# A change to a kernel

A Trainium2 kernel in raw Bass. Each change is traced through the code before it is run; then its result is given, and at the end why.

## The inputs

From the reference program:

~~~python
kernel_name = 'mk_adj_resnorm_d1_adj_r2_b730fe'
_drawn_inputs = setup_inputs
def setup_inputs(seed: int=0):
    np.random.seed(seed)
    _w = jnp.asarray
    def _rec_inputs():
        import jax
        import jax.numpy as jnp
        _gk = jax.random.key(seed)
        x = -0.001003 + 1 * jax.random.normal(jax.random.fold_in(_gk, 1), (8192, 128), jnp.float32)
        _w = (1.0 + jnp.arange(8192, dtype=jnp.float32)) ** (-0.5)
        _w = _w / _w.mean()
        _pij = jnp.clip(0.000488281 * _w[:, None] * _w[None, :], 0.0, 1.0)
        _a = jax.random.uniform(jax.random.fold_in(_gk, 2), (8192, 8192)) < _pij
        _af = _a.astype(jnp.float32)
        _af = _af * jax.random.uniform(jax.random.fold_in(_gk, 3), (8192, 8192), jnp.float32, 0.05, 0.999999)
        adj = _af
        return (x, adj)
    x, adj = _rec_inputs()
    def _L0_gnn_setup():
        import jax, jax.numpy as jnp
        import numpy as np
        N = 3072
        HID = 128
        T = 350
        DENSITY = 0.05
        key = jax.random.key(seed)
        k1, k2, k3, k4, k5, k6 = jax.random.split(key, 6)
        h = jax.random.normal(k1, (N, HID), dtype=jnp.float32)
        a = jax.random.uniform(k2, (N, N), dtype=jnp.float32)
        mask = jax.random.uniform(k3, (N, N)) < DENSITY
        adj = jnp.where(mask, a, 0.0)
        simlar = jax.random.normal(k4, (N, N), dtype=jnp.float32)
        s = 1.0 / np.sqrt(HID)
        W_proj = jax.random.uniform(k5, (HID, HID), minval=-s, maxval=s, dtype=jnp.float32)
        b_proj = jnp.zeros((HID,), dtype=jnp.float32)
        W_gcn = jax.random.uniform(k6, (HID, HID), minval=-s, maxval=s, dtype=jnp.float32)
        b_gcn = jnp.zeros((HID,), dtype=jnp.float32)
        return {'h': h, 'adj': adj, 'simlar': simlar, 'W_proj': W_proj, 'b_proj': b_proj, 'W_gcn': W_gcn, 'b_gcn': b_gcn}
    _L0_gnn_all = _L0_gnn_setup()
    _L0_gnn_in = {k: v for k, v in _L0_gnn_all.items() if k in ('W_proj', 'b_proj', 'W_gcn', 'b_gcn')}
    del _L0_gnn_all
    return {'x': x, 'adj': adj, 'L0_gnn_W_proj': _L0_gnn_in['W_proj'], 'L0_gnn_b_proj': _L0_gnn_in['b_proj'], 'L0_gnn_W_gcn': _L0_gnn_in['W_gcn'], 'L0_gnn_b_gcn': _L0_gnn_in['b_gcn']}
def setup_inputs(seed=0):
    import zlib
    import numpy as np
    out = dict(_drawn_inputs(seed))
    spreads = {'L0_gnn_b_proj': (0.0, 0.1), 'L0_gnn_b_gcn': (0.0, 0.1)}
    factors = {}
    for name, (base, spread) in spreads.items():
        noise = np.random.default_rng([zlib.crc32(name.encode()), seed]).standard_normal(out[name].shape)
        drawn = base * np.exp(spread * noise) if base else spread * noise
        out[name] = jnp.asarray(drawn.astype(out[name].dtype))
    for name, factor in factors.items():
        out[name] = (out[name] * factor).astype(out[name].dtype)
    return out
~~~

## The kernel

This version passes the check below.

~~~python
from contextlib import ExitStack
import concourse.bass as bass
import concourse.mybir as mybir
from concourse.alu_op_type import AluOpType as ALU
F32 = mybir.dt.float32
BF16 = mybir.dt.bfloat16
I32 = mybir.dt.int32
ACT = mybir.ActivationFunctionType
AX = mybir.AxisListType
TOP = 350
EPS = 1e-5
D = 128
GROUP = 512
TILES = GROUP // D
CHUNK = 1024
QUARTER = CHUNK // 4
WIDE = 2 * CHUNK
RUN = WIDE // 4
BLOCKS = CHUNK // D
STRIPS = GROUP // 32
FEW = STRIPS // TILES
HALF = GROUP // 2
A_RING = 3
T_RING = 4
SYNC_ROWS = 1
FOLD_ROWS = 4
FOLDS = 128 // FOLD_ROWS
PRE_BEHIND, G_BEHIND = 2, 7
LARGEST = 3.4028234663852886e38
FIRST_TANH = 17
G_EARLY = 13
LEAD = 2
WARM = 10
STEP_BITS = 30
def build(nc, x, adj, w_proj, b_proj, w_gcn, b_gcn, eye, same_row, same_fold, fold, out):
    N = x.shape[0]
    GROUPS = N // GROUP
    CHUNKS = N // CHUNK
    WIDES = N // WIDE
    ROW_TILES = N // D
    ALL = GROUPS * CHUNKS
    ALL_WIDE = GROUPS * WIDES
    LAST = ALL - CHUNKS
    RELU_AT, TURN_AT, FINISH_AT = CHUNKS // 4 + 1, CHUNKS // 2, 3 * CHUNKS // 4
    X_STEPS = N // GROUP
    COUNTS = (GROUPS - 1) * WIDES
    by_fold = [not (n % WIDES == WIDES - 1) for n in range(COUNTS)]
    fold_index = [by_fold[:n].count(True) for n in range(COUNTS + 1)]
    BY_ACT = 2 * (COUNTS - fold_index[COUNTS])
    PER_TWO = 2 * by_fold[:2 * WIDES].count(False)
    PAIRS = (GROUPS - 1) // 2
    assert BY_ACT > PAIRS * PER_TWO
    assert CHUNKS % 4 == 0 and GROUPS >= 4
    ctx = ExitStack()
    with ctx:
        def sb(name, shape, dt=F32):
            return ctx.enter_context(nc.sbuf_tensor(name, shape, dt))
        def sem(name):
            return ctx.enter_context(nc.semaphore(name))
        a_tiles = sb("a_tiles", [D, A_RING, STRIPS, RUN])
        t_tiles = sb("t_tiles", [D, T_RING, BLOCKS * GROUP])
        g_sb = sb("g_sb", [D, CHUNKS, BLOCKS, D])
        junk_sb = sb("junk", [D, (STRIPS - FEW) * QUARTER // 2])
        junk = junk_sb[:, :].bitcast(BF16).rearrange("p (i n) -> p i n", n=QUARTER)
        x_sb = sb("x_sb", [D, GROUP])
        feat = sb("feat", [D, GROUP])
        y_sb = sb("y_sb", [D, GROUP])
        o_sb = sb("o_sb", [D, GROUP])
        eye_sb = sb("eye_sb", [D, D])
        fold_sb = sb("fold_sb", [D, FOLDS])
        fold_bf = sb("fold_bf", [D, FOLDS], BF16)
        bp_sb = sb("bp_sb", [D, 1])
        bg_sb = sb("bg_sb", [D, 1])
        stats = sb("stats", [D, TILES, 6])
        mean = sb("mean", [D, TILES])
        diff = sb("diff", [D, TILES])
        m2 = sb("m2", [D, TILES])
        var_eps = sb("var_eps", [D, TILES])
        rstd = sb("rstd", [D, TILES])
        minus_half = sb("minus_half", [D, TILES])
        a_count = sb("a_count", [D, CHUNKS, 2])
        f_count = sb("f_count", [D, COUNTS])
        s_count = sb("s_count", [D, BY_ACT])
        bound = sb("bound", [D, 2 + GROUPS - 1 + PAIRS + 1])
        bound_max = sb("bound_max", [D, 3])
        bound_all = sb("bound_all", [1, 3])
        over_i = sb("over_i", [1, 1], I32)
        x_all = g_sb[:, :, :, :].rearrange("p (w u) b d -> p w (u b) d", u=2)
        wp_sb = junk_sb[:, 0:D]
        wg_sb = junk_sb[:, D:2 * D]
        x_t = (feat, y_sb, o_sb, x_sb)
        same_row_sb, same_fold_sb = t_tiles[:, 0, 0:D], t_tiles[:, 0, D:2 * D]
        h2_t = t_tiles[:, T_RING - 1, :].rearrange("p (s m q r) -> p s m q r", s=2, q=4, r=32)
        acc = ctx.enter_context(nc.psum_tensor("acc", [D, 2, GROUP], F32))
        work = ctx.enter_context(nc.psum_tensor("work", [D, 6, GROUP], F32))
        last_acc = (acc[:, (GROUPS - 1) % 2, 0:HALF], work[:, 5, 0:HALF])
        late_banks = (work[:, 4, :], acc[:, 1, :], work[:, 5, :], work[:, 3, :])
        def g_bank(m):
            return acc[:, m % 2, :] if m < X_STEPS - 4 else late_banks[m - X_STEPS + 4]
        warm_set = sem("warm_set")
        eye_loaded = sem("eye_loaded")
        proj_loaded = sem("proj_loaded")
        gcn_loaded = sem("gcn_loaded")
        consts_loaded = sem("consts_loaded")
        same_loaded = sem("same_loaded")
        x_first_loaded = [sem(f"x_first_loaded{q}") for q in range(4)]
        x_wide_loaded = [sem(f"x_wide_loaded{w}") for w in range(1, WIDES)]
        xt_ready = sem("xt_ready")
        xt_copied = sem("xt_copied")
        pre_ready = sem("pre_ready")
        h2_ready = sem("h2_ready")
        g_ready = sem("g_ready")
        g_copied = sem("g_copied")
        half_set = sem("half_set")
        a_half_loaded = [sem(f"a_half_loaded{s}") for s in range(A_RING)]
        a_loaded = [sem(f"a_loaded{s}") for s in range(A_RING)]
        x_loaded = sem("x_loaded")
        cut_ready = sem("cut_ready")
        squared_v = sem("squared_v")
        squared_s = sem("squared_s")
        turned = sem("turned")
        filtered = sem("filtered")
        used = sem("used")
        a_counted = sem("a_counted")
        folded = sem("folded")
        s_counted = sem("s_counted")
        counts_clear = sem("counts_clear")
        f_counted = sem("f_counted")
        fold_ready = sem("fold_ready")
        feat_ready = sem("feat_ready")
        feat_turned = sem("feat_turned")
        y_ready = sem("y_ready")
        stats_ready = sem("stats_ready")
        mv_ready = sem("mv_ready")
        norm_step = sem("norm_step")
        o_ready = sem("o_ready")
        o_stored = sem("o_stored")
        bound_mm = sem("bound_mm")
        bound_step = sem("bound_step")
        bound_turned = sem("bound_turned")
        flag_ready = sem("flag_ready")
        e_loaded = sem("e_loaded")
        e_squared = sem("e_squared")
        e_filtered = sem("e_filtered")
        e_step = sem("e_step")
        e_kept = sem("e_kept")
        e_turned = sem("e_turned")
        e_copied = sem("e_copied")
        e_acc = sem("e_acc")
        e_y = sem("e_y")
        e_mv = sem("e_mv")
        e_pool = sem("e_pool")
        e_out = sem("e_out")
        e_stored = sem("e_stored")
        block = ctx.enter_context(nc.Block())
        out_rows = out.rearrange("(g t p) d -> g p t d", p=D, t=TILES)
        x_rows = x.rearrange("(g t p) d -> g p t d", p=D, t=TILES)
        e_a, e_b = (a_tiles[:, n, :, :].rearrange("p s n -> p (s n)") for n in range(2))
        e_f = t_tiles[:, 0:2, :].rearrange("p s n -> p (s n)")[:, 0:N]
        def wait_slot(engine, n):
            done = n - A_RING + 1
            if done <= COUNTS and by_fold[done - 1]:
                engine.wait_ge(folded, fold_index[done])
            elif done <= COUNTS:
                engine.wait_ge(s_counted, 2 * (done - fold_index[done]))
            else:
                engine.wait_ge(a_counted, 4 * (done - COUNTS))
            engine.wait_ge(turned, 2 * done)
        def wait_landed(engine, n):
            later = n // A_RING
            engine.wait_ge(a_loaded[n % A_RING], 256 + 64 * (4 - SYNC_ROWS) * later)
            if later:
                engine.wait_ge(a_half_loaded[n % A_RING], 64 * SYNC_ROWS * later)
        def slot_pieces(n, rows):
            g, w = divmod(n, WIDES)
            strips = adj[(GROUPS - 1 - g) * GROUP:(GROUPS - g) * GROUP, :].rearrange("(i c) n -> c i n", c=32)
            return [(a_tiles[32 * q + j:32 * q + 32:4, n % A_RING, :, :],
                     strips[j::4, :, w * WIDE + q * RUN:w * WIDE + (q + 1) * RUN]) for j in rows for q in (0, 2, 1, 3)]
        def a_chunk(k):
            low = k % 2 * QUARTER
            return a_tiles[:, k // 2 % A_RING, :, low:low + QUARTER]
        on_vector = [k % 2 == 0 if k < LAST else k < ALL - 1 and k % 4 != 3 for k in range(ALL)]
        def squares_of_kind(k):
            return on_vector[:k + 1].count(on_vector[k])
        def wait_squared(engine, k):
            engine.wait_ge(squared_v if on_vector[k] else squared_s, squares_of_kind(k))
        EXACT_STEPS = 2 + 6 * STEP_BITS + 11
        search_i = sb("search_i", [D, 4], I32)
        thr_i, cand_i, bit_i, ok_i = (search_i[:, n:n + 1] for n in range(4))
        kept_count = sb("kept_count", [D, 2])
        cnt, need = kept_count[:, 0:1], kept_count[:, 1:2]
        def exact_rows(dve, V, moments):
            with dve.Fori(0, ROW_TILES) as t:
                base = t * EXACT_STEPS
                thr_f, cand_f = thr_i[:, :].bitcast(F32), cand_i[:, :].bitcast(F32)
                dve.wait_ge(e_loaded, 48 * t + 48)
                V.scalar_tensor_tensor(e_b, e_a, 0.0, e_a, ALU.max, ALU.mult).then_inc(e_squared, 1)
                dve.wait_ge(e_filtered, t + 1)
                V.memset(thr_i[:, :], 0).then_inc(e_step, 1)
                V.memset(bit_i[:, :], 1 << (STEP_BITS - 1)).then_inc(e_step, 1)
                with dve.Fori(0, STEP_BITS) as b:
                    at = base + 2 + 6 * b
                    dve.wait_ge(e_step, at)
                    V.tensor_tensor(cand_i[:, :], thr_i[:, :], bit_i[:, :], ALU.bitwise_or).then_inc(e_step, 1)
                    dve.wait_ge(e_step, at + 1)
                    V.tensor_scalar(e_f, e_a, cand_f, None, ALU.is_ge, ALU.add, accum_out=cnt[:, :]).then_inc(e_step, 1)
                    dve.wait_ge(e_step, at + 2)
                    V.tensor_scalar(ok_i[:, :], cnt[:, :], float(TOP), -1.0, ALU.is_ge, ALU.mult).then_inc(e_step, 1)
                    dve.wait_ge(e_step, at + 3)
                    V.tensor_tensor(ok_i[:, :], ok_i[:, :], bit_i[:, :], ALU.bitwise_and).then_inc(e_step, 1)
                    dve.wait_ge(e_step, at + 4)
                    V.tensor_tensor(thr_i[:, :], thr_i[:, :], ok_i[:, :], ALU.bitwise_or).then_inc(e_step, 1)
                    V.tensor_single_scalar(bit_i[:, :], bit_i[:, :], 1, ALU.logical_shift_right).then_inc(e_step, 1)
                at = base + 2 + 6 * STEP_BITS
                dve.wait_ge(e_step, at)
                V.tensor_scalar(e_f, e_a, thr_f, None, ALU.is_gt, ALU.add, accum_out=cnt[:, :]).then_inc(e_step, 1)
                dve.wait_ge(e_step, at + 1)
                V.tensor_scalar(need[:, :], cnt[:, :], -1.0, float(TOP), ALU.mult, ALU.add).then_inc(e_step, 1)
                V.tensor_scalar(e_f, e_a, thr_f, None, ALU.is_equal).then_inc(e_step, 1)
                dve.wait_ge(e_step, at + 3)
                V.tensor_tensor_scan(e_b, e_f, e_f, 0.0, ALU.add, ALU.max).then_inc(e_step, 1)
                dve.wait_ge(e_step, at + 4)
                V.scalar_tensor_tensor(e_f, e_b, need[:, :], e_f, ALU.is_le, ALU.mult).then_inc(e_step, 1)
                dve.wait_ge(e_step, at + 5)
                V.scalar_tensor_tensor(e_b, e_a, thr_f, e_f, ALU.is_gt, ALU.add).then_inc(e_step, 1)
                dve.wait_ge(e_step, at + 6)
                for c in range(CHUNKS):
                    w, u = divmod(c, 2)
                    to = e_f[:, c * CHUNK:(c + 1) * CHUNK].rearrange("p (b q r) -> p q b r", q=4, r=32)
                    kept, mask = (e[:, w * WIDE:(w + 1) * WIDE].rearrange("p (q u b r) -> p u q b r", q=4, u=2, r=32)[:, u]
                                  for e in (e_a, e_b))
                    ins = V.tensor_tensor(to, kept, mask, ALU.mult)
                ins.then_inc(e_kept, 1)
                for n in range(ROW_TILES // 4):
                    m = t * (ROW_TILES // 4) + n
                    dve.wait_ge(e_turned, m + 1)
                    if n == 0:
                        dve.wait_ge(e_kept, t + 1)
                    V.tensor_copy(e_b[:, n * GROUP:(n + 1) * GROUP], work[:, n % 2, :]).then_inc(e_copied, 1)
                dve.wait_ge(e_acc, t + 1)
                V.tensor_tensor(feat[:, 0:D], acc[:, 0, 0:D], x_sb[:, D:2 * D], ALU.add).then_inc(e_y, 1)
                dve.wait_ge(e_y, 2 * t + 1)
                V.scalar_tensor_tensor(y_sb[:, 0:D], feat[:, 0:D], 0.0, x_sb[:, 0:D], ALU.max, ALU.add)\
                    .then_inc(e_y, 1)
                dve.wait_ge(e_y, 2 * t + 2)
                V.bn_stats(stats[:, 0, :], y_sb[:, 0:D]).then_inc(e_step, 1)
                moments(e_step, at + 7, slice(0, 1), e_mv)
        @block.sync
        def _(sp):
            for q in range(4):
                at = q * GROUP
                sp.dma_start(x_all[:, 0, q * TILES:(q + 1) * TILES, :],
                             x[at:at + GROUP, :].rearrange("(p t) d -> p t d", t=TILES)).then_inc(x_first_loaded[q], 16)
            for w in range(1, WIDES):
                sp.dma_start(x_all[:, w, :, :].rearrange("p (a t) d -> p a (t d)", t=TILES),
                             x[w * WIDE:(w + 1) * WIDE, :].rearrange("(a p t) d -> p a (t d)", p=D, t=TILES))\
                    .then_inc(x_wide_loaded[w - 1], 16)
            for dst, src in ((bg_sb[:, :], b_gcn.rearrange("(d a) -> d a", a=1)), (fold_sb[:, :], fold)):
                sp.dma_start(dst, src).then_inc(consts_loaded, 16)
            sp.wait_ge(pre_ready, X_STEPS)
            def rows_in_and_out(g):
                if g >= 1:
                    sp.wait_ge(y_ready, g + 2)
                sp.dma_start(x_sb[:, :].rearrange("p (t d) -> p t d", t=TILES), x_rows[GROUPS - 1 - g])\
                    .then_inc(x_loaded, 16)
                if g >= 1:
                    sp.wait_ge(o_ready, g)
                    sp.dma_start(out_rows[GROUPS - g], o_sb[:, :].rearrange("p (t d) -> p t d", t=TILES))\
                        .then_inc(o_stored, 16)
            for n in range(A_RING, ALL_WIDE):
                wait_slot(sp, n)
                for dst, src in slot_pieces(n, range(4 - SYNC_ROWS, 4)):
                    sp.dma_start(dst, src).then_inc(a_half_loaded[n % A_RING], 16)
                g, w = divmod(n, WIDES)
                if w == WIDES // 2 and g >= 1:
                    rows_in_and_out(g - 1)
            sp.wait_ge(used, T_RING + ALL - 3)
            for dst, src in ((same_row_sb, same_row), (same_fold_sb, same_fold)):
                sp.dma_start(dst, src).then_inc(same_loaded, 16)
            rows_in_and_out(GROUPS - 1)
            for half in range(2):
                sp.wait_ge(o_ready, GROUPS + half)
                tiles = slice(2 * half, 2 * half + 2)
                sp.dma_start(out_rows[0, :, tiles, :], o_sb[:, half * HALF:(half + 1) * HALF]
                             .rearrange("p (t d) -> p t d", t=2)).then_inc(o_stored, 16)
            sp.wait_ge(flag_ready, 1)
            over = sp.value_load(over_i[0:1, 0:1])
            with sp.If(over > 0):
                adj_tiles = adj.rearrange("(t p) n -> t p n", p=D)
                x_tiles = x.rearrange("(t p) d -> t p d", p=D)
                with sp.Fori(0, ROW_TILES) as t:
                    sp.wait_ge(e_out, t + 1)
                    sp.dma_start(e_a, adj_tiles[bass.ds(t, 1)].rearrange("a p n -> (a p) n")).then_inc(e_loaded, 16)
                    sp.dma_start(x_sb[:, 0:D], x_tiles[bass.ds(t, 1)].rearrange("a p n -> (a p) n"))\
                        .then_inc(e_loaded, 16)
                    sp.dma_start(x_sb[:, D:2 * D], b_gcn.rearrange("(a d) -> a d", a=1).broadcast_to([D, D]))\
                        .then_inc(e_loaded, 16)
        @block.vector
        def _(dve):
            V = nc.vector
            def finish(g):
                dve.wait_ge(feat_turned, g + 2)
                dve.wait_ge(x_loaded, 16 * (g + 1))
                if g >= 1:
                    dve.wait_ge(o_ready, g)
                V.tensor_tensor(y_sb[:, :], acc[:, g % 2, :], x_sb[:, :], ALU.add).then_inc(y_ready, 1)
                dve.wait_ge(y_ready, g + 3)
                if g >= 1:
                    dve.wait_ge(mv_ready, g)
                for t in range(TILES):
                    V.bn_stats(stats[:, t, :], y_sb[:, t * D:(t + 1) * D]).then_inc(stats_ready, 1)
                moments(stats_ready, (TILES + 4) * g + TILES, slice(0, TILES), mv_ready)
            def moments(step, at, tiles, done):
                half = stats[:, tiles, :]
                dve.wait_ge(step, at)
                V.tensor_tensor(mean[:, tiles], half[:, :, 1], half[:, :, 4], ALU.add).then_inc(step, 1)
                V.tensor_tensor(diff[:, tiles], half[:, :, 1], half[:, :, 4], ALU.subtract).then_inc(step, 1)
                V.tensor_tensor(m2[:, tiles], half[:, :, 2], half[:, :, 5], ALU.add).then_inc(step, 1)
                dve.wait_ge(step, at + 3)
                V.tensor_scalar(mean[:, tiles], mean[:, tiles], 0.5, None, ALU.mult)
                V.scalar_tensor_tensor(diff[:, tiles], diff[:, tiles], 0.25, diff[:, tiles], ALU.mult, ALU.mult)
                V.tensor_scalar(m2[:, tiles], m2[:, tiles], 1.0 / D, EPS, ALU.mult, ALU.add).then_inc(step, 1)
                dve.wait_ge(step, at + 4)
                V.tensor_tensor(var_eps[:, tiles], m2[:, tiles], diff[:, tiles], ALU.add).then_inc(done, 1)
            def square(k):
                a = a_chunk(k)
                wait_landed(dve, k // 2)
                V.scalar_tensor_tensor(a, a, 0.0, a, ALU.max, ALU.mult).then_inc(squared_v, 1)
            def turn(k):
                wait_squared(dve, k)
                dve.wait_ge(used, k + 1)
                if k == T_RING - 1:
                    dve.wait_ge(g_ready, X_STEPS)
                V.transpose(t_tiles[:, k % T_RING, :].rearrange("p (b i r) -> p i b r", i=STRIPS, r=32),
                            a_chunk(k).rearrange("p i (b r) -> p i b r", r=32)).then_inc(turned, 1)
            V.memset(t_tiles[:, T_RING - 1, 0:GROUP // 2], 0.0).then_inc(warm_set, 1)
            V.memset(f_count[:, :], 0.0).then_inc(counts_clear, 1)
            dve.sem_inc(y_ready, 2)
            for k in range(ALL):
                g, c = divmod(k, CHUNKS)
                if on_vector[k]:
                    square(k)
                if k == 0:
                    turn(0)
                    dve.wait_ge(consts_loaded, 32)
                    V.tensor_copy(fold_bf[:, :], fold_sb[:, :]).then_inc(fold_ready, 1)
                elif k >= LAST:
                    turn(k - 1)
                elif k % 2 == 0:
                    turn(k - 1)
                    turn(k)
                if c == FINISH_AT and 1 <= g < GROUPS - 1:
                    finish(g - 1)
            turn(ALL - 1)
            finish(GROUPS - 2)
            STEPS = (TILES + 4) * (GROUPS - 1)
            def add_half(half):
                dve.wait_ge(feat_turned, GROUPS + 1 + half)
                cols = slice(half * HALF, (half + 1) * HALF)
                V.tensor_tensor(y_sb[:, cols], work[:, 2 + half, cols], x_sb[:, cols], ALU.add).then_inc(y_ready, 1)
                dve.wait_ge(y_ready, GROUPS + 2 + half)
                for t in range(2 * half, 2 * half + 2):
                    V.bn_stats(stats[:, t, :], y_sb[:, t * D:(t + 1) * D]).then_inc(stats_ready, 1)
                moments(stats_ready, STEPS + 6 * half + 2, slice(2 * half, 2 * half + 2), mv_ready)
            def scale_half(half):
                dve.wait_ge(norm_step, 2 * GROUPS - 1 + half)
                for t in range(2 * half, 2 * half + 2):
                    ins = V.tensor_scalar(o_sb[:, t * D:(t + 1) * D], y_sb[:, t * D:(t + 1) * D], mean[:, t:t + 1],
                                          rstd[:, t:t + 1], ALU.subtract, ALU.mult)
                ins.then_inc(o_ready, 1)
            dve.wait_ge(x_loaded, 16 * GROUPS)
            dve.wait_ge(o_ready, GROUPS - 1)
            dve.wait_ge(mv_ready, GROUPS - 1)
            dve.wait_ge(bound_mm, 3)
            V.tensor_reduce(bound[:, 0:2], work[:, 4, 0:CHUNKS * 2].rearrange("p (c t) -> p t c", t=2),
                            AX.X, ALU.add).then_inc(bound_step, 1)
            V.tensor_reduce(bound[:, 2:GROUPS + 1], work[:, 4, D:D + COUNTS].rearrange("p (g c) -> p g c", c=WIDES),
                            AX.X, ALU.add).then_inc(bound_step, 1)
            paired = 2 * D + PAIRS * PER_TWO
            V.tensor_reduce(bound[:, GROUPS + 1:GROUPS + 1 + PAIRS], work[:, 4, 2 * D:paired]
                            .rearrange("p (g c) -> p g c", c=PER_TWO), AX.X, ALU.add).then_inc(bound_step, 1)
            V.tensor_reduce(bound[:, GROUPS + 1 + PAIRS:], work[:, 4, paired:2 * D + BY_ACT], AX.X, ALU.add)\
                .then_inc(bound_step, 1)
            dve.wait_ge(bound_step, 4)
            for t, cols in enumerate((slice(0, 2), slice(2, GROUPS + 1), slice(GROUPS + 1, GROUPS + 2 + PAIRS))):
                V.tensor_reduce(bound_max[:, t:t + 1], bound[:, cols], AX.X, ALU.max).then_inc(bound_step, 1)
            add_half(0)
            dve.wait_ge(bound_turned, 3)
            V.tensor_reduce(bound_all[:, :], work[0:1, 0, 0:3 * D].rearrange("p (t d) -> p t d", t=3), AX.X, ALU.max)\
                .then_inc(bound_step, 1)
            dve.wait_ge(bound_step, 8)
            V.tensor_tensor(bound_all[:, 1:2], bound_all[:, 1:2], bound_all[:, 2:3], ALU.add).then_inc(bound_step, 1)
            dve.wait_ge(bound_step, 9)
            V.tensor_tensor(bound_all[:, 0:1], bound_all[:, 0:1], bound_all[:, 1:2], ALU.max).then_inc(bound_step, 1)
            dve.wait_ge(bound_step, 10)
            V.tensor_scalar(over_i[:, :], bound_all[:, 0:1], TOP + 0.5, None, ALU.is_gt).then_inc(flag_ready, 1)
            add_half(1)
            dve.wait_ge(o_stored, 16 * (GROUPS - 1))
            scale_half(0)
            scale_half(1)
            dve.wait_ge(flag_ready, 1)
            over = dve.value_load(over_i[0:1, 0:1])
            with dve.If(over > 0):
                dve.wait_ge(o_ready, GROUPS + 1)
                exact_rows(dve, V, moments)
        @block.scalar
        def _(act):
            S = nc.scalar
            act.dma_start(eye_sb[:, :], eye).then_inc(eye_loaded, 16)
            act.dma_start(wp_sb[:, :], w_proj).then_inc(proj_loaded, 16)
            act.dma_start(bp_sb[:, :], b_proj.rearrange("(d a) -> d a", a=1)).then_inc(proj_loaded, 16)
            act.dma_start(wg_sb[:, :], w_gcn).then_inc(gcn_loaded, 16)
            act.sem_inc(f_counted, 4)
            def square(k):
                act.wait_ge(cut_ready, squares_of_kind(k))
                S.activation(a_chunk(k), a_chunk(k), ACT.Square).then_inc(squared_s, 1)
            def count_last_group(k):
                c = k - LAST
                wait_squared(act, k)
                for part, strips in enumerate((slice(0, FEW), slice(FEW, STRIPS))):
                    if c + part >= 1:
                        act.wait_ge(a_counted, 2 * c + part)
                    S.activation(junk[:, 0:strips.stop - strips.start, :], a_chunk(k)[:, strips, :], ACT.Sign,
                                 accum_out=a_count[:, c, part:part + 1]).then_inc(a_counted, 1)
            def count_turned(k):
                at = 2 * (k // 2 - fold_index[k // 2]) + k % 2
                act.wait_ge(turned, k + 1)
                S.activation(a_chunk(k), a_chunk(k), ACT.Sign, accum_out=s_count[:, at:at + 1]).then_inc(s_counted, 1)
            def count_folded(n):
                act.wait_ge(folded, fold_index[n] + 1)
                sums = work[:, fold_index[n] % 4, :]
                S.activation(sums, sums, ACT.Sign, accum_out=f_count[:, n:n + 1]).then_inc(f_counted, 1)
            def filter(k):
                act.wait_ge(turned, k + 1)
                t = t_tiles[:, k % T_RING, :]
                S.activation(t, t, ACT.Tanh).then_inc(filtered, 1)
            def relu(g):
                act.wait_ge(used, T_RING + CHUNKS * (g + 1))
                act.wait_ge(feat_turned, g + 1)
                S.activation(feat[:, :], acc[:, g % 2, :], ACT.Relu, bias=bg_sb[:, :]).then_inc(feat_ready, 1)
            g_flat = g_sb[:, :, :, :].rearrange("p c b d -> p (c b d)")
            def copy_g(m):
                act.wait_ge(g_ready, m + 1)
                S.activation(g_flat[:, m * GROUP:(m + 1) * GROUP], g_bank(m), ACT.Copy).then_inc(g_copied, 1)
            for s in range(G_EARLY + G_BEHIND):
                if s < X_STEPS:
                    act.wait_ge(xt_ready, s + 1)
                    if s >= 4:
                        act.wait_ge(pre_ready, s - 3)
                    S.activation(x_t[s % 4][:, :].rearrange("d (p t) -> d p t", t=TILES),
                                 work[:, s % 3, :].rearrange("d (t p) -> d p t", t=TILES), ACT.Copy).then_inc(xt_copied, 1)
                m = s - PRE_BEHIND
                if 0 <= m < X_STEPS:
                    w, q = divmod(m, 4)
                    if m == 0:
                        act.wait_ge(proj_loaded, 32)
                    act.wait_ge(pre_ready, m + 1)
                    if w >= 2:
                        act.wait_ge(g_ready, 4 * (w - 1))
                    S.activation(h2_t[:, w % 2, :, q, :], work[:, 3 + m % 3, :].rearrange("p (m r) -> p m r", r=32),
                                 ACT.Tanh, bias=bp_sb[:, :]).then_inc(h2_ready, 1)
                if s >= G_BEHIND:
                    copy_g(s - G_BEHIND)
                if s == FIRST_TANH:
                    filter(0)
            square(1)
            for m in range(G_EARLY, X_STEPS):
                copy_g(m)
            act.wait_ge(consts_loaded, 32)
            act.wait_ge(counts_clear, 1)
            for k in range(ALL):
                g, c = divmod(k, CHUNKS)
                if LAST <= k:
                    if not on_vector[k]:
                        square(k)
                    if k < ALL - 1:
                        count_last_group(k)
                    if k == LAST + 1 and not by_fold[COUNTS - 1]:
                        count_turned(LAST - 1)
                    filter(k - 1)
                elif k % 2 == 1 and k >= 3:
                    filter(k - 2)
                    if not by_fold[k // 2 - 1]:
                        count_turned(k - 2)
                    square(k)
                    filter(k - 1)
                    if not by_fold[k // 2]:
                        count_turned(k - 1)
                if k % 2 == 1 and 3 <= k <= LAST + 1 and by_fold[(k - 3) // 2]:
                    count_folded((k - 3) // 2)
                if c == RELU_AT and g >= 1:
                    relu(g - 1)
            filter(ALL - 1)
            count_last_group(ALL - 1)
            act.wait_ge(feat_turned, GROUPS)
            for half in range(2):
                act.wait_ge(used, T_RING + ALL + half)
                cols = slice(half * HALF, (half + 1) * HALF)
                S.activation(feat[:, cols], last_acc[half], ACT.Relu, bias=bg_sb[:, :])\
                    .then_inc(feat_ready, 1)
            act.wait_ge(flag_ready, 1)
            over = act.value_load(over_i[0:1, 0:1])
            out_tiles = out.rearrange("(t p) d -> t p d", p=D)
            with act.If(over > 0):
                act.wait_ge(o_stored, 16 * (GROUPS + 1))
                with act.Fori(0, ROW_TILES) as t:
                    act.wait_ge(e_squared, t + 1)
                    S.activation(e_a, e_b, ACT.Tanh).then_inc(e_filtered, 1)
                    act.wait_ge(e_out, t + 2)
                    act.dma_start(out_tiles[bass.ds(t, 1)].rearrange("a p n -> (a p) n"), o_sb[:, 0:D])\
                        .then_inc(e_stored, 16)
                    act.wait_ge(e_stored, 16 * t + 16)
            act.wait_ge(o_stored, 16 * (GROUPS + 1))
        @block.tensor
        def _(pe):
            T = nc.tensor
            pe.sem_inc(used, T_RING)
            pe.sem_inc(feat_turned, 1)
            pe.wait_ge(warm_set, 1)
            clear = t_tiles[:, T_RING - 1, 0:GROUP // 2].bitcast(BF16)
            for n in range(WARM):
                T.matmul(work[:, 5, :], clear[:, 0:D], clear, start=True, stop=True)
            pe.wait_ge(eye_loaded, 16)
            def make_g(m):
                w, n = divmod(m, 4)
                pe.wait_ge(h2_ready, 4 * w + 4)
                if m == 0:
                    pe.wait_ge(gcn_loaded, 16)
                if 2 <= m < X_STEPS - 4:
                    pe.wait_ge(g_copied, m - 1)
                elif m == X_STEPS - 3:
                    pe.wait_ge(g_copied, m - 1)
                for b in range(TILES):
                    rows = h2_t[:, w % 2, n * TILES + b, :, :].rearrange("p q r -> p (q r)")
                    ins = T.matmul(g_bank(m)[:, b * D:(b + 1) * D], rows, wg_sb[:, :], start=True, stop=True)
                ins.then_inc(g_ready, 1)
            for s in range(G_EARLY + G_BEHIND):
                if s < X_STEPS:
                    w, q = divmod(s, 4)
                    if w == 0:
                        pe.wait_ge(x_first_loaded[q], 16)
                    elif q == 0:
                        pe.wait_ge(x_wide_loaded[w - 1], 16)
                    if s >= 3:
                        pe.wait_ge(xt_copied, s - 2)
                    for t in range(TILES):
                        ins = T.transpose(work[:, s % 3, t * D:(t + 1) * D], x_all[:, w, q * TILES + t, :], eye_sb[:, :])
                    ins.then_inc(xt_ready, 1)
                m = s - PRE_BEHIND
                if 0 <= m < X_STEPS:
                    if m == 0:
                        pe.wait_ge(proj_loaded, 32)
                    pe.wait_ge(xt_copied, m + 1)
                    if m >= 3:
                        pe.wait_ge(h2_ready, m - 2)
                    T.matmul(work[:, 3 + m % 3, :], wp_sb[:, :], x_t[m % 4][:, :], start=True, stop=True)\
                        .then_inc(pre_ready, 1)
                if s >= G_BEHIND:
                    make_g(s - G_BEHIND)
            def fold_slot(n):
                wait_squared(pe, 2 * n)
                wait_squared(pe, 2 * n + 1)
                pe.wait_ge(f_counted, fold_index[n] + 1)
                upper = a_tiles[:, n % A_RING, :, :].bitcast(BF16).rearrange("p i (n two) -> p i n two", two=2)
                for i in range(STRIPS):
                    w = i % 4
                    ins = T.matmul(work[32 * w:32 * w + 32, fold_index[n] % 4, :], fold_bf[:, :], upper[:, i, :, 1],
                                   start=(i < 4), stop=(i >= STRIPS - 4))
                ins.then_inc(folded, 1)
            def multiply(k):
                g, c = divmod(k, CHUNKS)
                if c == 0 and g >= 1:
                    pe.wait_ge(y_ready, g + 1)
                pe.wait_ge(filtered, k + 1)
                if k == 0:
                    pe.wait_ge(g_copied, X_STEPS - 5)
                elif k < CHUNKS:
                    pe.wait_ge(g_copied, max(X_STEPS - 5, 2 * c + 2))
                for b in range(BLOCKS):
                    ins = T.matmul(acc[:, g % 2, :], g_sb[:, c, b, :], t_tiles[:, k % T_RING, b * GROUP:(b + 1) * GROUP],
                                   start=(c == 0 and b == 0), stop=(c == CHUNKS - 1 and b == BLOCKS - 1))
                ins.then_inc(used, 1)
            def multiply_half(k, half, low, high):
                c = k % CHUNKS
                pe.wait_ge(filtered, k + 1)
                for b in range(low, high):
                    at = b * GROUP + half * HALF
                    ins = T.matmul(last_acc[half], g_sb[:, c, b, :], t_tiles[:, k % T_RING, at:at + HALF],
                                   start=(c == 0 and b == 0), stop=(c == CHUNKS - 1 and b == BLOCKS - 1))
                if high == BLOCKS:
                    ins.then_inc(used, 1)
            def multiply_last_group(k):
                c = k % CHUNKS
                if c == 0:
                    pe.wait_ge(y_ready, GROUPS)
                pe.wait_ge(filtered, k + 1)
                for b in range(BLOCKS):
                    for half in range(2):
                        at = b * GROUP + half * HALF
                        ins = T.matmul(last_acc[half], g_sb[:, c, b, :], t_tiles[:, k % T_RING, at:at + HALF],
                                       start=(c == 0 and b == 0), stop=False)
                ins.then_inc(used, 1)
            def turn_back_half(half):
                pe.wait_ge(feat_ready, GROUPS + half)
                for t in range(2 * half, 2 * half + 2):
                    ins = T.transpose(work[:, 2 + half, t * D:(t + 1) * D], feat[:, t * D:(t + 1) * D], eye_sb[:, :])
                ins.then_inc(feat_turned, 1)
            def turn_back(g):
                pe.wait_ge(feat_ready, g + 1)
                for t in range(TILES):
                    ins = T.transpose(acc[:, g % 2, t * D:(t + 1) * D], feat[:, t * D:(t + 1) * D], eye_sb[:, :])
                ins.then_inc(feat_turned, 1)
            multiply(0)
            pe.wait_ge(fold_ready, 1)
            fold_slot(0)
            for m in range(G_EARLY, X_STEPS):
                make_g(m)
            for k in range(ALL):
                g, c = divmod(k, CHUNKS)
                if k % 2 == 1 and 1 < k < LAST and by_fold[k // 2]:
                    fold_slot(k // 2)
                if 2 <= k < CHUNKS:
                    multiply(k - 1)
                elif CHUNKS < k < LAST + LEAD:
                    multiply(k - LEAD)
                elif k > CHUNKS:
                    multiply_last_group(k - LEAD)
                if c == TURN_AT and g >= 1:
                    turn_back(g - 1)
            for k in range(ALL - LEAD, ALL - 1):
                multiply_last_group(k)
            multiply_half(ALL - 1, 0, 0, BLOCKS)
            pe.wait_ge(f_counted, 4 + fold_index[COUNTS])
            pe.wait_ge(s_counted, 2 * (COUNTS - fold_index[COUNTS]))
            pe.wait_ge(a_counted, 2 * CHUNKS)
            pe.wait_ge(same_loaded, 32)
            T.matmul(work[:, 4, 0:CHUNKS * 2], same_row_sb, a_count[:, :, :].rearrange("p c t -> p (c t)"),
                     start=True, stop=True).then_inc(bound_mm, 1)
            T.matmul(work[:, 4, D:D + COUNTS], same_fold_sb, f_count[:, :], start=True, stop=True).then_inc(bound_mm, 1)
            T.matmul(work[:, 4, 2 * D:2 * D + BY_ACT], same_row_sb, s_count[:, :], start=True, stop=True)\
                .then_inc(bound_mm, 1)
            multiply_half(ALL - 1, 1, 0, BLOCKS // 2)
            turn_back_half(0)
            pe.wait_ge(bound_step, 7)
            for t in range(3):
                T.transpose(work[0:1, 0, t * D:(t + 1) * D], bound_max[:, t:t + 1], eye_sb[:, :]).then_inc(bound_turned, 1)
            multiply_half(ALL - 1, 1, BLOCKS // 2, BLOCKS)
            turn_back_half(1)
            pe.wait_ge(flag_ready, 1)
            over = pe.value_load(over_i[0:1, 0:1])
            with pe.If(over > 0):
                with pe.Fori(0, ROW_TILES) as t:
                    pe.wait_ge(e_kept, t + 1)
                    for n in range(ROW_TILES // 4):
                        if n >= 2:
                            pe.wait_ge(e_copied, t * (ROW_TILES // 4) + n - 1)
                        for w in range(4):
                            m = 4 * n + w
                            ins = T.transpose(work[:, n % 2, w * D:(w + 1) * D], e_f[:, m * D:(m + 1) * D], eye_sb[:, :])
                        ins.then_inc(e_turned, 1)
                    pe.wait_ge(e_copied, (t + 1) * (ROW_TILES // 4))
                    for n in range(ROW_TILES):
                        c, b = divmod(n, BLOCKS)
                        ins = T.matmul(acc[:, 0, 0:D], e_b[:, n * D:(n + 1) * D], g_sb[:, c, b, :],
                                       start=(n == 0), stop=(n == ROW_TILES - 1))
                    ins.then_inc(e_acc, 1)
        @block.gpsimd
        def _(pool):
            G = nc.gpsimd
            G.memset(minus_half[:, :], -0.5).then_inc(half_set, 1)
            pool.wait_ge(half_set, 1)
            def normalise(g):
                y = y_sb[:, :].rearrange("p (t d) -> p t d", t=TILES)
                o = o_sb[:, :].rearrange("p (t d) -> p t d", t=TILES)
                if g >= 1:
                    pool.wait_ge(o_ready, g)
                    pool.wait_ge(o_stored, 16 * g)
                pool.wait_ge(mv_ready, g + 1)
                G.tensor_tensor(o, y, mean[:, :].unsqueeze(2).broadcast_to([D, TILES, D]), ALU.subtract)\
                    .then_inc(norm_step, 1)
                G.tensor_tensor(rstd[:, :], var_eps[:, :], minus_half[:, :], ALU.pow).then_inc(norm_step, 1)
                pool.wait_ge(norm_step, 2 * g + 2)
                G.tensor_tensor(o, o, rstd[:, :].unsqueeze(2).broadcast_to([D, TILES, D]), ALU.mult).then_inc(o_ready, 1)
            def cut(k):
                a = a_chunk(k)
                wait_landed(pool, k // 2)
                wait_squared(pool, k - 1)
                G.tensor_scalar(a, a, LARGEST, 0.0, ALU.min, ALU.max).then_inc(cut_ready, 1)
            for n in range(ALL_WIDE):
                if n == 0:
                    pool.wait_ge(x_first_loaded[3], 16)
                elif n == A_RING:
                    cut(1)
                if n >= A_RING:
                    if not on_vector[2 * n - 3]:
                        cut(2 * n - 3)
                    wait_slot(pool, n)
                for dst, src in slot_pieces(n, range(4) if n < A_RING else range(4 - SYNC_ROWS)):
                    pool.dma_start(dst, src).then_inc(a_loaded[n % A_RING], 16)
                g, w = divmod(n, WIDES)
                if w == 1 and g >= 2:
                    normalise(g - 2)
            cut(ALL - 1)
            normalise(GROUPS - 2)
            pool.wait_ge(o_ready, GROUPS - 1)
            for half in range(2):
                tiles = slice(2 * half, 2 * half + 2)
                pool.wait_ge(mv_ready, GROUPS + half)
                G.tensor_tensor(rstd[:, tiles], var_eps[:, tiles], minus_half[:, tiles], ALU.pow).then_inc(norm_step, 1)
            pool.wait_ge(flag_ready, 1)
            over = pool.value_load(over_i[0:1, 0:1])
            with pool.If(over > 0):
                pool.wait_ge(o_stored, 16 * (GROUPS + 1))
                pool.sem_inc(e_out, 1)
                with pool.Fori(0, ROW_TILES) as t:
                    pool.wait_ge(e_mv, t + 1)
                    G.tensor_tensor(o_sb[:, 0:D], y_sb[:, 0:D], mean[:, 0:1].broadcast_to([D, D]),
                                    ALU.subtract).then_inc(e_pool, 1)
                    G.tensor_tensor(rstd[:, 0:1], var_eps[:, 0:1], minus_half[:, 0:1], ALU.pow).then_inc(e_pool, 1)
                    pool.wait_ge(e_pool, 2 * t + 2)
                    G.tensor_tensor(o_sb[:, 0:D], o_sb[:, 0:D], rstd[:, 0:1].broadcast_to([D, D]), ALU.mult)\
                        .then_inc(e_out, 1)
_INS = ["x", "adj", "L0_gnn_W_proj", "L0_gnn_b_proj", "L0_gnn_W_gcn", "L0_gnn_b_gcn"]
def kernel(**inputs):
    import numpy as np
    import concourse.bacc as bacc
    from concourse.bass_utils import run_bass_kernel_spmd
    nc = bacc.Bacc("TRN2", target_bir_lowering=False, num_devices=1)
    row = np.arange(D)
    arrays = {f"in_{name}": np.ascontiguousarray(inputs[name]) for name in _INS}
    arrays["in_eye"] = np.eye(D, dtype=np.float32)
    arrays["in_same_row"] = (row[:, None] % 32 == row[None, :] % 32).astype(np.float32)
    folded = 32 // FOLD_ROWS
    arrays["in_same_fold"] = ((row[:, None] // 32 == row[None, :] // 32)
                              & (row[:, None] % folded == row[None, :] % folded)).astype(np.float32)
    arrays["in_fold"] = (row[:, None] // FOLD_ROWS == row[None, :FOLDS]).astype(np.float32)
    args = [nc.dram_tensor(name, a.shape, mybir.dt.from_np(a.dtype), kind="ExternalInput").ap() for name, a in arrays.items()]
    out = nc.dram_tensor("out_dram", arrays["in_x"].shape, F32, kind="ExternalOutput").ap()
    build(nc, *args, out)
    return run_bass_kernel_spmd(nc, [arrays], core_ids=[0]).results[0]["out_dram"]
~~~

## The check

Each version is built for the chip and then run in the instruction-level simulator with its race detector on. The run must end, and the outputs must be finite and agree with the reference within bounds. A version can fail by a data race, a semaphore race, a deadlock, NaN or inf, wrong values, a read of memory that it has not written, or a refusal by the build. The simulator fills memory that was never written with NaN and refuses most reads of bytes that still belong to an earlier tile.

## Change 1, to the kernel above

~~~diff
--- before.py
+++ after.py
@@ -179,7 +179,7 @@
         def a_chunk(k):
             low = k % 2 * QUARTER
             return a_tiles[:, k // 2 % A_RING, :, low:low + QUARTER]
-        on_vector = [k % 2 == 0 if k < LAST else k < ALL - 1 and k % 4 != 3 for k in range(ALL)]
+        on_vector = [k % 2 == 0 or k == 1 if k < LAST else k < ALL - 1 and k % 4 != 3 for k in range(ALL)]
         def squares_of_kind(k):
             return on_vector[:k + 1].count(on_vector[k])
         def wait_squared(engine, k):
@@ -340,12 +340,15 @@
                 g, c = divmod(k, CHUNKS)
                 if on_vector[k]:
                     square(k)
+                if k < 2:
+                    turn(k)
                 if k == 0:
-                    turn(0)
                     dve.wait_ge(consts_loaded, 32)
                     V.tensor_copy(fold_bf[:, :], fold_sb[:, :]).then_inc(fold_ready, 1)
-                elif k >= LAST:
+                if k >= LAST:
                     turn(k - 1)
+                elif k == 2:
+                    turn(2)
                 elif k % 2 == 0:
                     turn(k - 1)
                     turn(k)
@@ -463,7 +466,7 @@
                     copy_g(s - G_BEHIND)
                 if s == FIRST_TANH:
                     filter(0)
-            square(1)
+            filter(1)
             for m in range(G_EARLY, X_STEPS):
                 copy_g(m)
             act.wait_ge(consts_loaded, 32)
@@ -479,7 +482,8 @@
                         count_turned(LAST - 1)
                     filter(k - 1)
                 elif k % 2 == 1 and k >= 3:
-                    filter(k - 2)
+                    if k > 3:
+                        filter(k - 2)
                     if not by_fold[k // 2 - 1]:
                         count_turned(k - 2)
                     square(k)
@@ -689,8 +693,6 @@
             for n in range(ALL_WIDE):
                 if n == 0:
                     pool.wait_ge(x_first_loaded[3], 16)
-                elif n == A_RING:
-                    cut(1)
                 if n >= A_RING:
                     if not on_vector[2 * n - 3]:
                         cut(2 * n - 3)
~~~

### Trace

**Step 1. The hunks, in order.**
- `on_vector`: index 1 becomes True. It feeds `squares_of_kind`, `wait_squared`, and semaphores `squared_v` and `squared_s`.
- Vector loop: a new `if k < 2: turn(k)`. The old `if k == 0 … elif k >= LAST` chain is split, `if k >= LAST` now heads a second chain, and `elif k == 2: turn(2)` is added. It touches `a_tiles`, `t_tiles` and `turned`.
- Scalar: `square(1)` becomes `filter(1)` before the late `copy_g` calls (`t_tiles` slot 1, `turned`, `filtered`).
- Scalar loop: `filter(k - 2)` is skipped at k = 3.
- Pool: `cut(1)` at n = 3 is removed (`cut_ready`).

Constants: N = 8192, GROUPS = 16, CHUNKS = 8, WIDES = 4, ALL = 128, LAST = 120, X_STEPS = 16, COUNTS = 60.

**Step 2. `on_vector` and the counts.** The conditional expression binds looser than `or`, so below LAST the value is `k % 2 == 0 or k == 1`, and the rest is unchanged. `squares_of_kind` gives 0→1, 1→2, 2→3, 4→4 on `squared_v`, and 3→1, 5→2 on `squared_s`. Vector squares run in the order 0, 1, 2, 4, so these values match the increments. `fold_slot(0)` then waits for `squared_v` ≥ 1 and ≥ 2, which is right.

**Step 3. The removed `cut(1)`.** Was the clamp feeding anything else? `square` on scalar waits `cut_ready` ≥ `squares_of_kind(k)`. The first scalar square is now k = 3 with value 1, and the first cut is `cut(3)` at n = 3, since `2 * n - 3` is 3 and `on_vector[3]` is False. `cut(3)` waits `squared_v` ≥ 3, from `square(2)`, and slot 1 landed. The counts agree. Chunk 1 is squared by `scalar_tensor_tensor(a, a, 0.0, a, ALU.max, ALU.mult)`, which does the relu itself. This removal holds.

**Step 4. The vector loop, k = 0.** The new text is:

`if k < 2: turn(k)`
`if k == 0:` wait and copy to `fold_bf`
`if k >= LAST: turn(k - 1)`
`elif k == 2: turn(2)`
`elif k % 2 == 0: turn(k - 1); turn(k)`

Does k = 0 stop after the `fold_bf` copy? Formerly the `elif` belonged to `if k == 0`, so it did. Now the last chain starts afresh. For k = 0, `k >= LAST` is false, `k == 2` is false and `k % 2 == 0` is true. So the machine issues `square(0)`, `turn(0)`, the copy, then `turn(-1)` and `turn(0)` again.

**Step 5. What `turn(-1)` does.** `wait_squared(dve, -1)`: `on_vector[-1]` is entry 127, where `k < ALL - 1` is false, so it is False. `on_vector[:0].count(False)` is 0, so the wait is `squared_s` ≥ 0, which holds at once. `used` ≥ 0 also holds at once. `k == T_RING - 1` is false, so the guard `g_ready` ≥ X_STEPS is skipped. Indices: −1 % 4 = 3 gives `t_tiles` slot 3. `a_chunk(-1)` has low = QUARTER, and −1 // 2 % 3 = 2 gives `a_tiles` slot 2. Both are legal shapes and in bounds, so the printed lines show no refusal by the build, provided a wait for 0 is accepted.

**Step 6. Who else uses those bytes then?** Slot 2 of `a_tiles` is filled by the pool's 16 DMAs for n = 2, counted on `a_loaded[2]`. Vector has waited only on `a_loaded[0]` (256), `consts_loaded`, `squared_v` and `used`. Nothing orders the transpose's read with those DMA writes, since vector has waited on no count that shows them landed. As the DMA page of the Trainium skill says, nothing orders DMAs across the 16 engines.

Slot 3 of `t_tiles` is the home of `h2_t` and of the warm-up operand `clear`. Scalar writes `h2_t` by Tanh, and tensor reads it in `make_g` until `g_ready` reaches 16. The only guard against that, the `g_ready` wait, sits under `k == T_RING - 1` and is not reached with k = −1. Tensor's warm-up matmuls also read columns 0 to 255 of slot 3. They come after `pe.sem_inc(used, T_RING)`, so the `used` wait by vector does not order them either. The Trainium skill's architecture page states that the engines run in parallel and that unsynchronised access to one memory is a real hazard. So `turn(-1)` overwrites `h2_t` with nothing ordering it against scalar's writes or tensor's reads in `make_g(0)` to `make_g(12)`. This is present on every schedule.

**Step 7. Could the slot 2 read be of memory never written?** Vector reaches it after slot 0 lands plus one square, one transpose and a copy. Slots 1 and 2 are 4 MiB loads queued behind slot 0, and each takes about 10 µs at the DMA page's rates. Parts of slot 2 may be unwritten, so NaN would be read as well. That depends on timing, whereas the missing order does not.

**Step 8. The second `turn(0)` and the counts.** `turned` now goes 1 (`turn(0)`), 2 (`turn(-1)`), 3 (`turn(0)` again), 4 (`turn(1)`). Scalar's `filter(0)` waits `turned` ≥ 1 and applies Tanh in place to slot 0, while vector's second `turn(0)` rewrites slot 0 after waiting only `squared_v` ≥ 1, from its own `square(0)`, and `used` ≥ 1, already 4 from the start. That is another unordered pair with `filter(0)`, and with `multiply(0)`'s reads. `filter(1)` waits `turned` ≥ 2, which `turn(-1)` satisfies, so it need not wait for chunk 1. Every later `turned` wait is two counts early: `filter(k)` needs k + 1 and gets it from the write of chunk k − 2.

**Step 9. Middle and last trips.** k = 1: `square(1)`, `turn(1)`, then no branch. k = 2: `square(2)`, `turn(2)`. k = 4: `turn(3)`, `turn(4)`, as before. k ≥ 120: `turn(k - 1)`, as before. Only k = 0 is mis-routed. No wait loses its increment, since `turned` has too many rather than too few, so no deadlock follows.

**Step 10. Scalar hunks.** `filter(1)` before `copy_g(13)`, with the skip at k = 3, keeps the order 0, 1, 2, and `filtered` counts match. `filter(1)` needs `turn(1)`, which vector issues without needing scalar's late `copy_g`, so no cycle closes.

**Step 11. Weighing.** The certain fault is the stray `turn(-1)` and second `turn(0)` at k = 0. They make unordered accesses to `t_tiles` slot 3, `a_tiles` slot 2 and `t_tiles` slot 0 on every schedule. A read of unwritten slot 2 bytes is possible on the same instruction but depends on timing. Wrong values or NaN would come later. The forecast is a failure by data race.

Verdict before the run: it fails with a data race (chance of passing: 3 in 100).

### Result

The version read memory that it had not written, or went out of bounds.

~~~text
RuntimeError: Attempt to read data for sbuf tensor a_tiles (id: 6) accessed memory that's partially uninitialized
~~~

## Trying a fix

Steps 4 to 7 found this fault. The message names `a_tiles`: `turn(-1)` transposes ring slot 2 at k = 0, having waited only for slot 0. The repair must keep k = 0 out of the last chain, which also removes the second `turn(0)`.

~~~diff
--- before.py
+++ after.py
@@ -346,5 +346,5 @@
                     dve.wait_ge(consts_loaded, 32)
                     V.tensor_copy(fold_bf[:, :], fold_sb[:, :]).then_inc(fold_ready, 1)
-                if k >= LAST:
+                elif k >= LAST:
                     turn(k - 1)
                 elif k == 2:
~~~

With `elif`, k = 0 ends after the `fold_bf` copy, and the transposes run 0, 1, 2, 3 once each, so `turned` again equals the chunk count. The risk is an order that scalar's old `square(1)` carried. `fold_slot(0)` writes bank 0 of `work`, whose last copy tensor has already awaited through `xt_copied`, and `fold_slot(1)` still waits for scalar's square of chunk 3, after the late `copy_g` calls. A pass is likely. Chance of passing: 92 in 100.

The patched version passed the check.

The pass confirms that the stray calls at k = 0 caused the refused read; the patched version was not run on a chip. The patch cures the fault: `elif` makes `turn(-1)` and the second `turn(0)` impossible, adds no wait, and gives up no part of the change. Nesting the `fold_bf` block under `if k < 2`, as the head of one chain, would do the same. The removed `cut(1)` and the early `filter(1)` were not tested alone.

## Why change 1 failed

The deciding rule is the check's own: most reads of memory that the version has not written are refused, this Vector transpose's among them. Behind it stands the DMA page's rule that data has landed only at the semaphore's full count, and for that slot the full count is on `a_loaded[2]`. Before the change, `elif k >= LAST` hung on `if k == 0`, so the first trip ended after the copy to `fold_bf`.

A chip could be harmed too (not run): `turn(-1)` overwrites `h2_t` unordered, and later `turned` waits pass two counts early.

The trace in hindsight. The mechanism was found, but step 7 ("That depends on timing, whereas the missing order does not") and step 11 ranked it below the race, with the timing not carried through.

The code gives an estimate. Each slot is 128 × 16 × 512 × 4 bytes = 4 MiB, so slots 1 and 2 need 8 MiB after slot 0. At 436 GB/s, the DMA page's fabric ceiling, that is about 19 µs. Vector spends about 4.3 µs on the 4096 elements of `square(0)` and, at the same one element per cycle, as much in `turn(0)`. If the constants have landed, as is likely, `turn(-1)` starts some 10 µs too early. The unwritten read was thus likely at that instruction. Step 7 also had NaN being read there, whereas the run refused the read itself.

The races of steps 6 and 8 cannot arise in the patched version, which makes neither stray call; no run reported them.

To carry over. When an if/elif chain is split, run the first index through every branch, and follow a Python index of −1 to its buffer slot. If nothing makes the read wait for that slot's load, expect an unwritten read as well as a race.
